# Retiming of the CIN kernel: X operand staged in PSUM, coefficient moves and transposes moved earlier, smaller weight loads, PE warm-up, padded context matmul

A Trainium2 kernel in raw Bass, reviewed for correctness before it was run.

## The reference

~~~python
import numpy as np
import jax
import jax.numpy as jnp
def _softmax(x, axis=-1):
    return jax.nn.softmax(x, axis=axis)
def _gelu(x):
    return jax.nn.gelu(x, approximate=True)
def _silu(x):
    return jax.nn.silu(x)
def _sigmoid(x):
    return jax.nn.sigmoid(x)
def _layernorm(x, axis=-1, eps=1e-05):
    m = jnp.mean(x, axis=axis, keepdims=True)
    v = jnp.var(x, axis=axis, keepdims=True)
    return (x - m) / jnp.sqrt(v + eps)
def _scatter_add(tgt, idx, src, axis=0):
    return tgt.at[idx].add(src)
def _segment_sum(src, seg, n):
    return jax.ops.segment_sum(src, seg, n)
kernel_name = 'mk_dlrm_tower_d1_rec_r8_039e06'
def setup_inputs(seed: int=0):
    np.random.seed(seed)
    _w = jnp.asarray
    def _rec_inputs():
        import jax
        import jax.numpy as jnp
        _tk = jax.random.key(seed)
        dense_ctx = jax.random.normal(jax.random.fold_in(_tk, 190), (512, 16), jnp.float32)
        ids = jnp.stack([jax.random.randint(jax.random.fold_in(_tk, 200 + f), (512,), 0, v, jnp.int32) for f, v in enumerate([125000, 1000, 1250, 125000, 12500, 1000, 1000, 1250, 12500, 1250, 1250, 125000, 1250, 1250, 1000, 1250, 12500, 1000, 1000, 1250, 1000, 12500, 1250, 12500, 12500, 1250, 1250, 1000, 12500, 1250, 1250, 1000])], axis=1)
        tbl_0 = 0.05 * jax.random.normal(jax.random.fold_in(_tk, 500 + 0), (125000, 64), jnp.float32)
        tbl_1 = 0.05 * jax.random.normal(jax.random.fold_in(_tk, 500 + 1), (1000, 64), jnp.float32)
        tbl_2 = 0.05 * jax.random.normal(jax.random.fold_in(_tk, 500 + 2), (1250, 64), jnp.float32)
        tbl_3 = 0.05 * jax.random.normal(jax.random.fold_in(_tk, 500 + 3), (125000, 64), jnp.float32)
        tbl_4 = 0.05 * jax.random.normal(jax.random.fold_in(_tk, 500 + 4), (12500, 64), jnp.float32)
        tbl_5 = 0.05 * jax.random.normal(jax.random.fold_in(_tk, 500 + 5), (1000, 64), jnp.float32)
        tbl_6 = 0.05 * jax.random.normal(jax.random.fold_in(_tk, 500 + 6), (1000, 64), jnp.float32)
        tbl_7 = 0.05 * jax.random.normal(jax.random.fold_in(_tk, 500 + 7), (1250, 64), jnp.float32)
        tbl_8 = 0.05 * jax.random.normal(jax.random.fold_in(_tk, 500 + 8), (12500, 64), jnp.float32)
        tbl_9 = 0.05 * jax.random.normal(jax.random.fold_in(_tk, 500 + 9), (1250, 64), jnp.float32)
        tbl_10 = 0.05 * jax.random.normal(jax.random.fold_in(_tk, 500 + 10), (1250, 64), jnp.float32)
        tbl_11 = 0.05 * jax.random.normal(jax.random.fold_in(_tk, 500 + 11), (125000, 64), jnp.float32)
        tbl_12 = 0.05 * jax.random.normal(jax.random.fold_in(_tk, 500 + 12), (1250, 64), jnp.float32)
        tbl_13 = 0.05 * jax.random.normal(jax.random.fold_in(_tk, 500 + 13), (1250, 64), jnp.float32)
        tbl_14 = 0.05 * jax.random.normal(jax.random.fold_in(_tk, 500 + 14), (1000, 64), jnp.float32)
        tbl_15 = 0.05 * jax.random.normal(jax.random.fold_in(_tk, 500 + 15), (1250, 64), jnp.float32)
        tbl_16 = 0.05 * jax.random.normal(jax.random.fold_in(_tk, 500 + 16), (12500, 64), jnp.float32)
        tbl_17 = 0.05 * jax.random.normal(jax.random.fold_in(_tk, 500 + 17), (1000, 64), jnp.float32)
        tbl_18 = 0.05 * jax.random.normal(jax.random.fold_in(_tk, 500 + 18), (1000, 64), jnp.float32)
        tbl_19 = 0.05 * jax.random.normal(jax.random.fold_in(_tk, 500 + 19), (1250, 64), jnp.float32)
        tbl_20 = 0.05 * jax.random.normal(jax.random.fold_in(_tk, 500 + 20), (1000, 64), jnp.float32)
        tbl_21 = 0.05 * jax.random.normal(jax.random.fold_in(_tk, 500 + 21), (12500, 64), jnp.float32)
        tbl_22 = 0.05 * jax.random.normal(jax.random.fold_in(_tk, 500 + 22), (1250, 64), jnp.float32)
        tbl_23 = 0.05 * jax.random.normal(jax.random.fold_in(_tk, 500 + 23), (12500, 64), jnp.float32)
        tbl_24 = 0.05 * jax.random.normal(jax.random.fold_in(_tk, 500 + 24), (12500, 64), jnp.float32)
        tbl_25 = 0.05 * jax.random.normal(jax.random.fold_in(_tk, 500 + 25), (1250, 64), jnp.float32)
        tbl_26 = 0.05 * jax.random.normal(jax.random.fold_in(_tk, 500 + 26), (1250, 64), jnp.float32)
        tbl_27 = 0.05 * jax.random.normal(jax.random.fold_in(_tk, 500 + 27), (1000, 64), jnp.float32)
        tbl_28 = 0.05 * jax.random.normal(jax.random.fold_in(_tk, 500 + 28), (12500, 64), jnp.float32)
        tbl_29 = 0.05 * jax.random.normal(jax.random.fold_in(_tk, 500 + 29), (1250, 64), jnp.float32)
        tbl_30 = 0.05 * jax.random.normal(jax.random.fold_in(_tk, 500 + 30), (1250, 64), jnp.float32)
        tbl_31 = 0.05 * jax.random.normal(jax.random.fold_in(_tk, 500 + 31), (1000, 64), jnp.float32)
        _rk = jax.random.fold_in(_tk, 7)
        W_top1 = 0.0606339 * jax.random.normal(jax.random.fold_in(_tk, 801), (272, 512), jnp.float32)
        W_top2 = 0.0441942 * jax.random.normal(jax.random.fold_in(_tk, 802), (512, 256), jnp.float32)
        W_top3 = 0.0625 * jax.random.normal(jax.random.fold_in(_tk, 803), (256, 1), jnp.float32)
        b_top1 = jnp.zeros((512,), jnp.float32)
        b_top2 = jnp.zeros((256,), jnp.float32)
        return (dense_ctx, ids, tbl_0, tbl_1, tbl_2, tbl_3, tbl_4, tbl_5, tbl_6, tbl_7, tbl_8, tbl_9, tbl_10, tbl_11, tbl_12, tbl_13, tbl_14, tbl_15, tbl_16, tbl_17, tbl_18, tbl_19, tbl_20, tbl_21, tbl_22, tbl_23, tbl_24, tbl_25, tbl_26, tbl_27, tbl_28, tbl_29, tbl_30, tbl_31, W_top1, b_top1, W_top2, b_top2, W_top3)
    dense_ctx, ids, tbl_0, tbl_1, tbl_2, tbl_3, tbl_4, tbl_5, tbl_6, tbl_7, tbl_8, tbl_9, tbl_10, tbl_11, tbl_12, tbl_13, tbl_14, tbl_15, tbl_16, tbl_17, tbl_18, tbl_19, tbl_20, tbl_21, tbl_22, tbl_23, tbl_24, tbl_25, tbl_26, tbl_27, tbl_28, tbl_29, tbl_30, tbl_31, W_top1, b_top1, W_top2, b_top2, W_top3 = _rec_inputs()
    def _L0_rec_setup():
        import jax, jax.numpy as jnp
        import numpy as np
        NUM_COLS = 32
        EMBED_DIM = 64
        LAYER_DIMS = [128, 128]
        BATCH = 1024
        def _cin_layer(X, prev_x, W, b):
            bsz, m, d = X.shape
            h = prev_x.shape[1]
            x_i = jnp.einsum('bmd,bhd->bmhd', X, prev_x).reshape(bsz, m * h, d)
            x_i = jnp.einsum('oc,bcd->bod', W, x_i) + b[None, :, None]
            return x_i
        key = jax.random.key(seed)
        k_x, k_w0, k_w1 = jax.random.split(key, 3)
        X = jax.random.normal(k_x, (BATCH, NUM_COLS, EMBED_DIM), dtype=jnp.float32)
        in0 = NUM_COLS * NUM_COLS
        in1 = NUM_COLS * LAYER_DIMS[0]
        W0 = jax.random.normal(k_w0, (LAYER_DIMS[0], in0), dtype=jnp.float32) * (1.0 / np.sqrt(in0))
        b0 = jnp.zeros((LAYER_DIMS[0],), dtype=jnp.float32)
        W1 = jax.random.normal(k_w1, (LAYER_DIMS[1], in1), dtype=jnp.float32) * (1.0 / np.sqrt(in1))
        b1 = jnp.zeros((LAYER_DIMS[1],), dtype=jnp.float32)
        return {'X': X, 'W0': W0, 'b0': b0, 'W1': W1, 'b1': b1}
    _L0_rec_all = _L0_rec_setup()
    _L0_rec_in = {k: v for k, v in _L0_rec_all.items() if k in ('W0', 'b0', 'W1', 'b1')}
    del _L0_rec_all
    return {'dense_ctx': dense_ctx, 'ids': ids, 'tbl_0': tbl_0, 'tbl_1': tbl_1, 'tbl_2': tbl_2, 'tbl_3': tbl_3, 'tbl_4': tbl_4, 'tbl_5': tbl_5, 'tbl_6': tbl_6, 'tbl_7': tbl_7, 'tbl_8': tbl_8, 'tbl_9': tbl_9, 'tbl_10': tbl_10, 'tbl_11': tbl_11, 'tbl_12': tbl_12, 'tbl_13': tbl_13, 'tbl_14': tbl_14, 'tbl_15': tbl_15, 'tbl_16': tbl_16, 'tbl_17': tbl_17, 'tbl_18': tbl_18, 'tbl_19': tbl_19, 'tbl_20': tbl_20, 'tbl_21': tbl_21, 'tbl_22': tbl_22, 'tbl_23': tbl_23, 'tbl_24': tbl_24, 'tbl_25': tbl_25, 'tbl_26': tbl_26, 'tbl_27': tbl_27, 'tbl_28': tbl_28, 'tbl_29': tbl_29, 'tbl_30': tbl_30, 'tbl_31': tbl_31, 'W_top1': W_top1, 'b_top1': b_top1, 'W_top2': W_top2, 'b_top2': b_top2, 'W_top3': W_top3, 'L0_rec_W0': _L0_rec_in['W0'], 'L0_rec_b0': _L0_rec_in['b0'], 'L0_rec_W1': _L0_rec_in['W1'], 'L0_rec_b1': _L0_rec_in['b1']}
def reference(dense_ctx, ids, tbl_0, tbl_1, tbl_2, tbl_3, tbl_4, tbl_5, tbl_6, tbl_7, tbl_8, tbl_9, tbl_10, tbl_11, tbl_12, tbl_13, tbl_14, tbl_15, tbl_16, tbl_17, tbl_18, tbl_19, tbl_20, tbl_21, tbl_22, tbl_23, tbl_24, tbl_25, tbl_26, tbl_27, tbl_28, tbl_29, tbl_30, tbl_31, W_top1, b_top1, W_top2, b_top2, W_top3, L0_rec_W0, L0_rec_b0, L0_rec_W1, L0_rec_b1):
    import jax
    import jax.numpy as jnp
    def _L0_rec_ref(X, W0, b0, W1, b1):
        import jax, jax.numpy as jnp
        import numpy as np
        NUM_COLS = 32
        EMBED_DIM = 64
        LAYER_DIMS = [128, 128]
        BATCH = 1024
        def _cin_layer(X, prev_x, W, b):
            bsz, m, d = X.shape
            h = prev_x.shape[1]
            x_i = jnp.einsum('bmd,bhd->bmhd', X, prev_x).reshape(bsz, m * h, d)
            x_i = jnp.einsum('oc,bcd->bod', W, x_i) + b[None, :, None]
            return x_i
        prev_x = X
        cin_outs = []
        for W, b in ((W0, b0), (W1, b1)):
            x_i = _cin_layer(X, prev_x, W, b)
            cin_outs.append(x_i.sum(axis=2))
            prev_x = x_i
        return jnp.concatenate(cin_outs, axis=1)
    e = jnp.stack([tbl_0[ids[:, 0]], tbl_1[ids[:, 1]], tbl_2[ids[:, 2]], tbl_3[ids[:, 3]], tbl_4[ids[:, 4]], tbl_5[ids[:, 5]], tbl_6[ids[:, 6]], tbl_7[ids[:, 7]], tbl_8[ids[:, 8]], tbl_9[ids[:, 9]], tbl_10[ids[:, 10]], tbl_11[ids[:, 11]], tbl_12[ids[:, 12]], tbl_13[ids[:, 13]], tbl_14[ids[:, 14]], tbl_15[ids[:, 15]], tbl_16[ids[:, 16]], tbl_17[ids[:, 17]], tbl_18[ids[:, 18]], tbl_19[ids[:, 19]], tbl_20[ids[:, 20]], tbl_21[ids[:, 21]], tbl_22[ids[:, 22]], tbl_23[ids[:, 23]], tbl_24[ids[:, 24]], tbl_25[ids[:, 25]], tbl_26[ids[:, 26]], tbl_27[ids[:, 27]], tbl_28[ids[:, 28]], tbl_29[ids[:, 29]], tbl_30[ids[:, 30]], tbl_31[ids[:, 31]]], axis=1)
    z = _L0_rec_ref(e, L0_rec_W0, L0_rec_b0, L0_rec_W1, L0_rec_b1)
    z = z.reshape(z.shape[0], -1)
    h = jnp.concatenate([z, dense_ctx], axis=1)
    h = jnp.maximum(h @ W_top1 + b_top1, 0.0)
    h = jnp.maximum(h @ W_top2 + b_top2, 0.0)
    y = h @ W_top3
    return y
_drawn_inputs = setup_inputs
def setup_inputs(seed=0):
    import zlib
    import numpy as np
    out = dict(_drawn_inputs(seed))
    spreads = {'b_top1': (0.0, 0.507),
     'b_top2': (0.0, 0.559),
     'L0_rec_b0': (0.0, 0.1),
     'L0_rec_b1': (0.0, 0.1)}
    factors = {'tbl_0': 8.0,
     'tbl_1': 8.0,
     'tbl_2': 8.0,
     'tbl_3': 8.0,
     'tbl_4': 8.0,
     'tbl_5': 8.0,
     'tbl_6': 8.0,
     'tbl_7': 8.0,
     'tbl_8': 8.0,
     'tbl_9': 8.0,
     'tbl_10': 8.0,
     'tbl_11': 8.0,
     'tbl_12': 8.0,
     'tbl_13': 8.0,
     'tbl_14': 8.0,
     'tbl_15': 8.0,
     'tbl_16': 8.0,
     'tbl_17': 8.0,
     'tbl_18': 8.0,
     'tbl_19': 8.0,
     'tbl_20': 8.0,
     'tbl_21': 8.0,
     'tbl_22': 8.0,
     'tbl_23': 8.0,
     'tbl_24': 8.0,
     'tbl_25': 8.0,
     'tbl_26': 8.0,
     'tbl_27': 8.0,
     'tbl_28': 8.0,
     'tbl_29': 8.0,
     'tbl_30': 8.0,
     'tbl_31': 8.0,
     'L0_rec_W0': 8.0,
     'L0_rec_W1': 5.523,
     'dense_ctx': 3.219}
    for name, (base, spread) in spreads.items():
        noise = np.random.default_rng([zlib.crc32(name.encode()), seed]).standard_normal(out[name].shape)
        drawn = base * np.exp(spread * noise) if base else spread * noise
        out[name] = jnp.asarray(drawn.astype(out[name].dtype))
    for name, factor in factors.items():
        out[name] = (out[name] * factor).astype(out[name].dtype)
    return out
~~~

## The kernel before

This version passed the check below.

~~~python
from contextlib import ExitStack
import numpy as np
import concourse.bass as bass
from concourse import mybir
B, F, DE, H = 512, 32, 64, 128
P = 128
NC = B // P
HF = F // 2
NS = HF // 2
NX = HF * HF
NBK = 2 * NS
BW = HF + 4
NP = NBK * BW
NQ = 4
CW = NP // NQ
TB = HF + 1
NT = NBK // NQ * TB
NN = NT + 1
BP = P // 2
KB = 4
NK = BP // KB
NJ = NK // 2
KP = 2 * KB
XW = HF + NS
PPS = 2
F1, F2 = 512, 256
DC = 16
NG = 8
NDT = (NN + 3) // 4
VORDER = [*[("cross", m) for m in range(HF, F)], *[("near", m) for m in range(HF)],
          *[("cross", m) for m in range(HF)], *[("near", m) for m in range(HF, F)]]
DSTART = (0, 0, 0, 0, 0, 5, 10, 14, NDT)
XPAIR = {j: j - 1 for j in range(1, NG)}
TILES, AHEAD, BEHIND = (7, 7, 7, 7, 7, 6, 0, 0), 16, 20
GFIELDS = (5, 4, 4, 4, 4, 4, 4, 3)
LAYER = {6: "h1", 7: "h2"}
def gather_group(f):
    return max(f - 1, 0) // 4
def coefficient_groups(j):
    return range(DSTART[j], DSTART[j + 1])
def bank_uses():
    uses = [("x", 0, g) for g in range(NG)]
    for c in range(NC):
        for j in range(NJ):
            if c == 0:
                uses += [("d", 0, n) for n in coefficient_groups(j)]
            elif j in LAYER:
                uses.append((LAYER[j], c - 1, 0))
            if c < NC - 1 and j in XPAIR:
                uses.append(("x", c + 1, XPAIR[j]))
        if c:
            uses.append(("y", c - 1, 0))
        if c < NC - 1:
            uses.append(("x", c + 1, NG - 1))
    return uses
def build(nc, ids, tables, near_a, near_b, cross_a, cross_b, w1t, w0z, b0, b1, ctxt, wt1, bt1, wt2, bt2, wt3, out):
    f32, i32 = mybir.dt.float32, mybir.dt.int32
    ALU, ACT = mybir.AluOpType, mybir.ActivationFunctionType
    with ExitStack() as ctx:
        def sb(name, shape, dt=f32):
            return ctx.enter_context(nc.sbuf_tensor(name, shape, dt))
        def sem(name):
            return ctx.enter_context(nc.semaphore(name))
        xt_n, u_n = BP * 2 * XW, CW * P
        U_AT = 2 * xt_n
        D_AT = U_AT + u_n
        MAIN_N = U_AT + 2 * u_n
        main = sb("main", [P, MAIN_N])
        XT = main[:, 0:U_AT].rearrange("p (c b m) -> p c b m", c=2, m=2 * XW)
        U = main[:, U_AT:MAIN_N].rearrange("p (c n h b) -> p c n h b", c=2, h=2, b=BP)
        W1T = main[:, U_AT:U_AT + F * H].rearrange("p (m o) -> p m o", m=F)
        near_at = U_AT + F * H
        NEAR, NEAR_B = [main[:, near_at + i * NQ * NN:near_at + (i + 1) * NQ * NN].rearrange("p (q n) -> p q n", q=NQ)
                        for i in range(2)]
        cross_at = near_at + 2 * NQ * NN
        CROSS, CROSS_B = [main[:, cross_at + i * NX:cross_at + (i + 1) * NX] for i in range(2)]
        assert cross_at + 2 * NX <= D_AT and NN <= CW
        D = main[:, D_AT:D_AT + NN * P].rearrange("p (n q m) -> p n q m", q=NQ, m=F)
        coef = sb("coef", [P, NN * H])
        DT = coef[:, :].rearrange("p (n o) -> p n o", o=H)
        FX = coef[:, 0:F * NX].rearrange("p (m n) -> p m n", m=F)
        def in_main(at, dims):
            return bass.AP(main[:, 0:1].tensor, at, [[MAIN_N, P]] + dims)
        def in_fx(at, dims):
            return bass.AP(coef[:, 0:1].tensor, at, [[NN * H, P]] + dims)
        PP = sb("PP", [P, PPS, KP, NP])
        W0Z = sb("W0Z", [P, 8, H])
        ZT = sb("ZT", [P, 2, P])
        XG = sb("XG", [P, F + 1, DE])
        WT1, WT1C, WT2 = sb("WT1", [P, 2, F1]), sb("WT1C", [DC, F1]), sb("WT2", [P, 4, F2])
        H1, H2, Y = sb("H1", [P, 4, P]), sb("H2", [P, 2, P]), sb("Y", [1, B])
        CTX = sb("CTX", [DC, B])
        ident = sb("ident", [P, P])
        idx = sb("idx", [P, NC, F], i32)
        b0s, b1s = sb("b0s", [P, 1]), sb("b1s", [P, 1])
        b64 = sb("b64", [P, 2])
        bt1s, bt2s, wt3s = sb("bt1s", [P, 4]), sb("bt2s", [P, 2]), sb("wt3s", [P, 2])
        psum = ctx.enter_context(nc.psum_tensor("psum", [P, 8, 512], f32))
        bank = [psum[:, i, :] for i in range(8)]
        ids_in, cross_in, near_in, small_in = sem("ids_in"), sem("cross_in"), sem("near_in"), sem("small_in")
        w1_in = [sem(f"w1_in{i}") for i in range(4)]
        w0z_in, mlp_in = sem("w0z_in"), sem("mlp_in")
        id_zero, id_done = sem("id_zero"), sem("id_done")
        gathered = [sem(f"gathered{i}") for i in range(NG)]
        zeroed = sem("zeroed")
        cross_sum, near_sum, b_sum = sem("cross_sum"), sem("near_sum"), sem("b_sum")
        v_mm, v_ev = sem("v_mm"), sem("v_ev")
        moved = sem("moved")
        dt_mm = sem("dt_mm")
        pair_act, pair_dve = sem("pair_act"), sem("pair_dve")
        x_mm = sem("x_mm")
        xt_full, wrapped = sem("xt_full"), sem("wrapped")
        pp_ready, e_ready = sem("pp_ready"), sem("e_ready")
        t_mm, u_ev = sem("t_mm"), sem("u_ev")
        z_mm, z_ev = sem("z_mm"), sem("z_ev")
        h1_mm, h1_ev, h2_mm, h2_ev = sem("h1_mm"), sem("h1_ev"), sem("h2_mm"), sem("h2_ev")
        y_mm, y_ev, out_done = sem("y_mm"), sem("y_ev"), sem("out_done")
        pair_uses = bank_uses()
        pair_bank, pair_out, counts = {}, {}, {pair_act: 0, pair_dve: 0}
        for i, use in enumerate(pair_uses):
            by = pair_dve if use[0] == "d" and use[2] % 2 else pair_act
            counts[by] += 1
            pair_bank[use] = 4 + i % 2
            pair_out[use] = by, counts[by]
        pair_before = dict(zip(pair_uses[2:], pair_uses))
        def coefficient_slot(n):
            return coef[:, 4 * n * H:min(4 * n + 4, NN) * H]
        block = ctx.enter_context(nc.Block())
        @block.sync
        def _(sp):
            sp.dma_start(idx[:, :, :], ids).then_inc(ids_in, 16)
            sp.dma_start(CROSS, cross_a).then_inc(cross_in, 16)
            sp.dma_start(CROSS_B, cross_b).then_inc(cross_in, 16)
            for i in (2, 3, 0, 1):
                sp.dma_start(W1T[:, 8 * i:8 * i + 8, :], w1t[:, 8 * i:8 * i + 8, :]).then_inc(w1_in[i], 16)
            sp.dma_start(W0Z[:, :, :], w0z).then_inc(w0z_in, 16)
            sp.dma_start(WT1[:, :, :], wt1[0:2 * P, :].rearrange("(k p) n -> p k n", p=P)).then_inc(mlp_in, 16)
            sp.dma_start(WT1C[:, :], wt1[2 * P:, :]).then_inc(mlp_in, 16)
            sp.dma_start(WT2[:, :, :], wt2.rearrange("(k p) n -> p k n", p=P)).then_inc(mlp_in, 16)
            sp.wait_ge(y_ev, 1)
            sp.dma_start(out.rearrange("b o -> o b"), Y[:, :]).then_inc(out_done, 16)
            sp.wait_ge(out_done, 16)
        @block.gpsimd
        def _(pool):
            pool.memset(ident[:, :], 0.0).then_inc(id_zero, 1)
            pool.wait_ge(id_zero, 1)
            pool.affine_select(out=ident[:, :], in_=ident[:, :], compare_op=ALU.not_equal, fill=1.0, base=0,
                               pattern=[[-1, P]], channel_multiplier=1).then_inc(id_done, 1)
            pool.wait_ge(ids_in, 16)
            for c in range(NC):
                if c:
                    pool.wait_ge(wrapped, c)
                for f in range(F):
                    g = gather_group(f)
                    if c and f == sum(GFIELDS[:g]):
                        pool.wait_ge(gathered[g], 16 * GFIELDS[g] * c)
                    if c and f % 4 == 0:
                        pool.wait_ge(x_mm, NG * (c - 1) + f // 4 + 1)
                    pool.indirect_dma_start(
                        out=XG[:, f, :], out_offset=None, in_=tables[f],
                        in_offset=bass.IndirectOffsetOnAxis(ap=idx[:, c, f:f + 1], axis=0),
                    ).then_inc(gathered[g], 16)
        @block.vector
        def _(dve):
            v = nc.vector
            dve.wait_ge(cross_in, 32)
            v.tensor_tensor(CROSS, CROSS, CROSS_B, ALU.add).then_inc(cross_sum, 1)
            ends = PP[:, :, :, :].rearrange("p s b (n w) -> p (s b) n w", w=BW)
            v.memset(ends[:, :, 0:1, BW - 1], 1.0).then_inc(zeroed, 1)
            v.memset(ends[:, :, 1:NBK, BW - 1], 0.0).then_inc(zeroed, 1)
            v.memset(NEAR[:, 1:NQ, NT:NN], 0.0).then_inc(zeroed, 1)
            dve.wait_ge(near_in, 48)
            for q, n in ((0, HF), (1, 0)):
                v.tensor_tensor(NEAR[:, q::2, n:NT], NEAR[:, q::2, n:NT], NEAR_B[:, q::2, n:NT], ALU.add).then_inc(near_sum, 1)
            dve.wait_ge(small_in, 96)
            v.tensor_scalar_mul(b64[:, 0:1], b0s[:, :], float(DE)).then_inc(b_sum, 1)
            v.tensor_scalar_mul(b64[:, 1:2], b1s[:, :], float(DE)).then_inc(b_sum, 1)
            def move(half, second):
                m0, base = (0, HF * NX) if half else (HF, 0)
                turn = 1 if half else -1
                for s in range(1 if second else 0, NS + 1):
                    if s == NS:
                        parts = (0, 4), (4, NS)
                    else:
                        cut = HF - s if half else s
                        parts = (0, cut), (cut, HF)
                    for j0, j1 in parts:
                        if j1 == j0:
                            continue
                        if s == NS:
                            q, n, step = 2 * half + j0 // 4, HF, TB
                        else:
                            q, n, step = 2 * half + s // 4, s % 4 * TB + j0, 1
                        d = in_main(D_AT + n * P + q * F + m0, [[step * P, j1 - j0], [1, HF]])
                        other = (j0 + turn * s) % HF
                        off = base + (other * NX + j0 * HF if second else j0 * NX + other * HF)
                        last = v.tensor_tensor(d, d, in_fx(off, [[NX + HF, j1 - j0], [1, HF]]), ALU.add)
                        if (s, j1) == (NS, NS):
                            last.then_inc(moved, 1)
                        yield
            def moves(half):
                yield from move(half, False)
                dve.wait_ge(moved, 3 - 2 * half)
                yield from move(half, True)
            def wrap_field(c):
                dve.wait_ge(gathered[0], 16 * GFIELDS[0] * (c + 1))
                v.tensor_copy(XG[:, F, :], XG[:, 0, :]).then_inc(wrapped, 1)
            def coefficients_out(n):
                if pair_out["d", 0, n][0] is pair_dve:
                    dve.wait_ge(dt_mm, n + 1)
                    slot = coefficient_slot(n)
                    v.tensor_copy(slot, bank[pair_bank["d", 0, n]][:, 0:slot.shape[1]]).then_inc(pair_dve, 1)
            dve.wait_ge(v_ev, F)
            for _ in moves(1):
                pass
            wrap_field(0)
            def repeat(c):
                dve.wait_ge(*pair_out["x", c, NG - 1])
                at = (c % 2) * xt_n
                v.tensor_copy(in_main(at, [[2 * XW, BP], [NS + F, 2], [1, NS]]),
                              in_main(at + HF, [[2 * XW, BP], [NS, 2], [1, NS]])).then_inc(xt_full, 1)
                dve.wait_ge(xt_full, c + 1)
            def products(c, j):
                n = NJ * c + j
                if n >= PPS:
                    dve.wait_ge(t_mm, 2 * (n - PPS + 1))
                pp = PP[:, n % PPS].rearrange("p b (s w) -> p b s w", w=BW)
                x0 = (c % 2) * xt_n + KP * j * 2 * XW + NS
                for g in range(2):
                    at = x0 + g * HF
                    v.tensor_tensor(pp[:, :, g * NS:(g + 1) * NS, 0:HF],
                                    in_main(at, [[2 * XW, KP], [0, NS], [1, HF]]),
                                    in_main(at, [[2 * XW, KP], [2 * g - 1, NS], [1, HF]]), ALU.mult)
                x = XT[:, c % 2, KP * j:KP * j + KP, NS:NS + F].rearrange("p b (g m) -> p b g m", g=2)
                v.tensor_tensor(pp[:, :, :, HF].rearrange("p b (g m) -> p b g m", g=2),
                                x[:, :, :, 0:NS], x[:, :, :, NS:HF], ALU.mult).then_inc(pp_ready, 1)
            rest = moves(0)
            for c in range(NC):
                repeat(c)
                for j in range(NJ):
                    products(c, j)
                    if c == 0 and j == 1:
                        dve.wait_ge(v_ev, 2 * F)
                    if c == 0 and j:
                        for _ in range(11):
                            next(rest, None)
                        for n in coefficient_groups(j - 1):
                            coefficients_out(n)
                    if j == NJ - 3 and c < NC - 1:
                        wrap_field(c + 1)
                if c == 0:
                    for n in coefficient_groups(NJ - 1):
                        coefficients_out(n)
            for k in (1, 3):
                dve.wait_ge(h1_mm, 4 * (NC - 1) + k + 1)
                v.tensor_scalar(H1[:, k, :], bank[k][:, 0:P], bt1s[:, k:k + 1], 0.0, ALU.add, ALU.max).then_inc(h1_ev, 1)
            dve.wait_ge(h2_mm, 2 * NC)
            v.tensor_scalar(H2[:, 1, :], bank[5][:, 0:P], bt2s[:, 1:2], 0.0, ALU.add, ALU.max).then_inc(h2_ev, 1)
        @block.scalar
        def _(act):
            a = nc.scalar
            def copy(dst, src):
                return a.activation(dst, src, ACT.Copy)
            for dst, src in ((NEAR[:, :, 0:NT], near_a), (NEAR_B[:, :, 0:NT], near_b), (NEAR[:, 0, NT:NN], b0)):
                act.dma_start(dst, src).then_inc(near_in, 16)
            for dst, src in ((b0s[:, :], b0), (b1s[:, :], b1), (bt1s[:, :], bt1), (bt2s[:, :], bt2),
                             (wt3s[:, :], wt3), (CTX[:, :], ctxt)):
                act.dma_start(dst, src).then_inc(small_in, 16)
            for n, (what, m) in enumerate(VORDER):
                act.wait_ge(v_mm, n + 1)
                src = bank[n % 4]
                if what == "near":
                    copy(D[:, :, :, m].rearrange("p n q -> p q n"),
                         src[:, 0:NQ * NN].rearrange("p (q n) -> p q n", q=NQ)).then_inc(v_ev, 1)
                elif m < HF:
                    copy(FX[:, m, :], src[:, 0:NX]).then_inc(v_ev, 1)
                else:
                    copy(FX[:, m, :].rearrange("p (j a) -> p a j", a=HF),
                         src[:, 0:NX].rearrange("p (a j) -> p a j", a=HF)).then_inc(v_ev, 1)
            def dt_out(n):
                if pair_out["d", 0, n][0] is pair_act:
                    act.wait_ge(dt_mm, n + 1)
                    slot = coefficient_slot(n)
                    copy(slot, bank[pair_bank["d", 0, n]][:, 0:slot.shape[1]]).then_inc(pair_act, 1)
            def x_out(c, g):
                act.wait_ge(x_mm, NG * c + g + 1)
                src = bank[pair_bank["x", c, g]].rearrange("p (m b) -> p b m", m=4)
                xt = XT[:, c % 2]
                at = NS + 4 * g
                copy(xt[0:64, :, at:at + 4], src[0:64, 0:BP, :])
                n = 4 if g < NG - 1 else 3
                last = copy(xt[64:128, :, at + 1:at + 1 + n], src[64:128, BP:P, 0:n])
                if n == 3:
                    last = copy(xt[64:128, :, NS:NS + 1], src[64:128, BP:P, 3:4])
                last.then_inc(pair_act, 1)
            def e_columns(n):
                c, j = divmod(n, NJ)
                act.wait_ge(*pair_out["x", c, NG - 1])
                if n >= PPS:
                    act.wait_ge(t_mm, 2 * (n - PPS + 1))
                copy(PP[:, n % PPS].rearrange("p b (s w) -> p b s w", w=BW)[:, :, :, HF + 1:HF + 3],
                     XT[:, c % 2, KP * j:KP * j + KP, NS:NS + F].rearrange("p b (s w) -> p b s w", w=2)).then_inc(e_ready, 1)
            for g in range(NG):
                x_out(0, g)
            e_columns(0)
            e_columns(1)
            act.wait_ge(b_sum, 2)
            def moments_out(c, k):
                n = NK * c + k
                act.wait_ge(t_mm, n + 1)
                if c == 1 and k == 0:
                    act.wait_ge(dt_mm, NDT)
                if c >= 2 and k == 0:
                    act.wait_ge(z_mm, c - 1)
                copy(U[:, c % 2, :, :, KB * k:KB * k + KB].rearrange("p n h i -> p h n i"),
                     psum[:, 2 * (n % 2):2 * (n % 2) + 2, 0:KB * CW].rearrange("p h (i n) -> p h n i", i=KB)).then_inc(u_ev, 1)
            def z_out(c):
                act.wait_ge(z_mm, c + 1)
                a.activation(ZT[:, 1, :], bank[6][:, 0:P], ACT.Identity, bias=b64[:, 1:2]).then_inc(z_ev, 1)
                a.activation(ZT[:, 0, :], bank[7][:, 0:P], ACT.Identity, bias=b64[:, 0:1]).then_inc(z_ev, 1)
            def layer_out(c, layer):
                src = bank[pair_bank[layer, c, 0]]
                if layer == "h1":
                    act.wait_ge(h1_mm, 4 * (c + 1))
                    for k in range(4):
                        last = a.activation(H1[:, k, :], src[:, k * P:k * P + P], ACT.Relu, bias=bt1s[:, k:k + 1])
                elif layer == "h2":
                    act.wait_ge(h2_mm, 2 * (c + 1))
                    for n in range(2):
                        last = a.activation(H2[:, n, :], src[:, n * P:n * P + P], ACT.Relu, bias=bt2s[:, n:n + 1])
                else:
                    act.wait_ge(y_mm, c + 1)
                    last = copy(Y[:, P * c:P * c + P], src[0:1, 0:P])
                last.then_inc(pair_act, 1)
            for c in range(NC):
                for j in range(NJ):
                    moments_out(c, 2 * j)
                    moments_out(c, 2 * j + 1)
                    if j < NJ - 2:
                        e_columns(NJ * c + j + 2)
                    if c == 0:
                        for n in coefficient_groups(j):
                            dt_out(n)
                    elif j in LAYER:
                        layer_out(c - 1, LAYER[j])
                    if c and j == 5:
                        z_out(c - 1)
                    if c < NC - 1 and j in XPAIR:
                        x_out(c + 1, XPAIR[j])
                if c:
                    layer_out(c - 1, "y")
                if c < NC - 1:
                    x_out(c + 1, NG - 1)
                    e_columns(NJ * (c + 1))
                    e_columns(NJ * (c + 1) + 1)
            z_out(NC - 1)
            for k in (0, 2):
                act.wait_ge(h1_mm, 4 * (NC - 1) + k + 1)
                a.activation(H1[:, k, :], bank[k][:, 0:P], ACT.Relu, bias=bt1s[:, k:k + 1]).then_inc(h1_ev, 1)
            act.wait_ge(h2_mm, 2 * (NC - 1) + 1)
            a.activation(H2[:, 0, :], bank[4][:, 0:P], ACT.Relu, bias=bt2s[:, 0:1]).then_inc(h2_ev, 1)
            act.wait_ge(y_mm, NC)
            copy(Y[:, B - P:B], bank[6][0:1, 0:P]).then_inc(y_ev, 1)
        @block.tensor
        def _(pe):
            mm, transpose = nc.tensor.matmul, nc.tensor.transpose
            for n, (what, m) in enumerate(VORDER):
                if n == 0:
                    pe.wait_ge(cross_sum, 1)
                if n == HF:
                    pe.wait_ge(near_sum, 2)
                    pe.wait_ge(zeroed, 3)
                if n < F and m % 8 == 0:
                    pe.wait_ge(w1_in[m // 8], 16)
                if n >= 4:
                    pe.wait_ge(v_ev, n - 3)
                pairs = CROSS if what == "cross" else NEAR.rearrange("p q n -> p (q n)")
                mm(bank[n % 4][:, 0:pairs.shape[1]], W1T[:, m, :], pairs, start=True, stop=True).then_inc(v_mm, 1)
            def coefficients(n):
                pe.wait_ge(*pair_out[pair_before["d", 0, n]])
                if n == 0:
                    pe.wait_ge(moved, 4)
                to = bank[pair_bank["d", 0, n]]
                for i in range(min(4, NN - 4 * n)):
                    last = transpose(to[:, i * P:(i + 1) * P], D[:, 4 * n + i].rearrange("p q m -> p (q m)"), ident[:, :])
                last.then_inc(dt_mm, 1)
            def x_group(c, g):
                pe.wait_ge(gathered[g], 16 * GFIELDS[g] * (c + 1))
                if g == NG - 1:
                    pe.wait_ge(wrapped, c + 1)
                if (use := ("x", c, g)) in pair_before:
                    pe.wait_ge(*pair_out[pair_before[use]])
                for i in range(4):
                    last = transpose(bank[pair_bank[use]][:, i * P:(i + 1) * P],
                                     XG[:, 4 * g + i:4 * g + i + 2, :].rearrange("p f d -> p (f d)"), ident[:, :])
                last.then_inc(x_mm, 1)
            pe.wait_ge(id_done, 1)
            for g in range(NG):
                x_group(0, g)
            def moments(c, k):
                n = NK * c + k
                if k % 2 == 0:
                    pe.wait_ge(pp_ready, n // 2 + 1)
                    pe.wait_ge(e_ready, n // 2 + 1)
                if n == 0:
                    pe.wait_ge(v_ev, 2 * F)
                if n >= 2:
                    pe.wait_ge(u_ev, n - 1)
                for i in range(KB):
                    for q in range(NQ):
                        for h in range(2):
                            lo = BP * h
                            last = mm(bank[2 * (n % 2) + h][F * q:F * q + F, i * CW:i * CW + CW],
                                      XT[lo:lo + BP, c % 2, KB * k + i, NS:NS + F],
                                      PP[lo:lo + BP, n // 2 % PPS, k % 2 * KB + i, q * CW:q * CW + CW], start=True, stop=True)
                last.then_inc(t_mm, 1)
            def contract(c):
                if c:
                    pe.wait_ge(z_ev, 2 * c)
                z1, z0 = bank[6][:, 0:P], bank[7][:, 0:P]
                pe.wait_ge(u_ev, NK * (c + 1))
                if c == 0:
                    pe.wait_ge(w0z_in, 16)
                for n in range(8):
                    mm(z0, W0Z[:, n, :], U[:, c % 2, n // 2 * BW + TB + n % 2].rearrange("p h b -> p (h b)"),
                       start=n == 0, stop=n == 7)
                    yield
                for n in range(NN):
                    if c == 0 and n % 4 == 0:
                        pe.wait_ge(*pair_out["d", 0, n // 4])
                    at = n // TB * BW + n % TB if n < NT else BW - 1
                    last = mm(z1, DT[:, n, :], U[:, c % 2, at].rearrange("p h b -> p (h b)"), start=n == 0, stop=n == NN - 1)
                    if n == NN - 1:
                        last.then_inc(z_mm, 1)
                    yield
            def context(c, k, to):
                mm(to, WT1C[:, k * P:k * P + P], CTX[:, P * c:P * c + P], start=True, stop=False)
            def layer_1(k, to):
                cols = slice(k * P, (k + 1) * P)
                mm(to, WT1[:, 0, cols], ZT[:, 0, :], start=False, stop=False)
                mm(to, WT1[:, 1, cols], ZT[:, 1, :], start=False, stop=True).then_inc(h1_mm, 1)
            def layer_2(n, to):
                for k in range(4):
                    last = mm(to, WT2[:, k, n * P:(n + 1) * P], H1[:, k, :], start=k == 0, stop=k == 3)
                last.then_inc(h2_mm, 1)
            def layer_3(to):
                for k in range(2):
                    last = mm(to, wt3s[:, k:k + 1], H2[:, k, :], start=k == 0, stop=k == 1)
                last.then_inc(y_mm, 1)
            def layers(c, layer):
                to = bank[pair_bank[layer, c, 0]]
                pe.wait_ge(*pair_out[pair_before[layer, c, 0]])
                if layer == "h1":
                    pe.wait_ge(z_ev, 2 * (c + 1))
                    pe.wait_ge(mlp_in, 48)
                    for k in range(4):
                        context(c, k, to[:, k * P:k * P + P])
                        layer_1(k, to[:, k * P:k * P + P])
                elif layer == "h2":
                    pe.wait_ge(*pair_out["h1", c, 0])
                    for n in range(2):
                        layer_2(n, to[:, n * P:n * P + P])
                else:
                    pe.wait_ge(*pair_out["h2", c, 0])
                    layer_3(to[0:1, 0:P])
            tiles = iter(())
            for c in range(NC):
                for j in range(NJ):
                    moments(c, 2 * j)
                    moments(c, 2 * j + 1)
                    for _ in range(TILES[j]):
                        next(tiles, None)
                    if c == 0:
                        for n in coefficient_groups(j):
                            coefficients(n)
                    elif j in LAYER:
                        layers(c - 1, LAYER[j])
                    if c < NC - 1 and j in XPAIR:
                        x_group(c + 1, XPAIR[j])
                tiles = contract(c)
                if c < NC - 1:
                    for _ in range(AHEAD):
                        next(tiles)
                if c:
                    layers(c - 1, "y")
                if c < NC - 1:
                    x_group(c + 1, NG - 1)
                    for _ in range(BEHIND):
                        next(tiles)
            for _ in tiles:
                pass
            pe.wait_ge(u_ev, NK * NC)
            for k in range(4):
                context(NC - 1, k, bank[k][:, 0:P])
            pe.wait_ge(z_ev, 2 * NC)
            for k in range(4):
                layer_1(k, bank[k][:, 0:P])
            pe.wait_ge(h1_ev, 4)
            for n in range(2):
                layer_2(n, bank[4 + n][:, 0:P])
            pe.wait_ge(h2_ev, 2)
            layer_3(bank[6][0:1, 0:P])
def kernel(**inputs):
    import concourse.bacc as bacc
    from concourse.bass_utils import run_bass_kernel_spmd
    a = {n: np.asarray(x) for n, x in inputs.items()}
    w0 = a["L0_rec_W0"].reshape(H, F, F)
    i, j = [], []
    for q in range(NQ):
        g = q // 2
        for block in range(4):
            s = 4 * (q % 2) + block
            for n, shift in [(n, s) for n in range(HF)] + [(s, NS)]:
                i.append(HF * g + n)
                j.append(HF * g + (n + (shift if g else -shift)) % HF)
    arrays = {
        "ids": a["ids"].reshape(NC, P, F).transpose(1, 0, 2),
        **{f"tbl_{f}": a[f"tbl_{f}"] for f in range(F)},
        "near_a": w0[:, i, j].reshape(H, NQ, NT), "near_b": w0[:, j, i].reshape(H, NQ, NT),
        "cross_a": w0[:, :HF, HF:].reshape(H, NX), "cross_b": w0[:, HF:, :HF].transpose(0, 2, 1).reshape(H, NX),
        "w1t": a["L0_rec_W1"].reshape(H, F, H).transpose(2, 1, 0),
        "w0z": w0.reshape(H, F, 4, 8).transpose(2, 1, 3, 0).reshape(P, 8, H),
        "b0": a["L0_rec_b0"].reshape(H, 1), "b1": a["L0_rec_b1"].reshape(H, 1),
        "ctxt": a["dense_ctx"].T, "wt1": a["W_top1"], "bt1": a["b_top1"].reshape(4, P).T,
        "wt2": a["W_top2"], "bt2": a["b_top2"].reshape(2, P).T, "wt3": a["W_top3"].reshape(2, P).T,
    }
    arrays = {n: np.ascontiguousarray(x) for n, x in arrays.items()}
    nc = bacc.Bacc("TRN2", target_bir_lowering=False, num_devices=1)
    d = {n: nc.dram_tensor(f"in_{n}", x.shape, mybir.dt.from_np(x.dtype), kind="ExternalInput").ap()
         for n, x in arrays.items()}
    out = nc.dram_tensor("out", (B, 1), mybir.dt.float32, kind="ExternalOutput").ap()
    build(nc, d["ids"], [d[f"tbl_{f}"] for f in range(F)], d["near_a"], d["near_b"], d["cross_a"], d["cross_b"],
          d["w1t"], d["w0z"], d["b0"], d["b1"], d["ctxt"], d["wt1"], d["bt1"], d["wt2"], d["bt2"], d["wt3"], out)
    r = run_bass_kernel_spmd(nc, [{f"in_{n}": x for n, x in arrays.items()}], core_ids=[0])
    return r.results[0]["out"]
~~~

## The change

The change shortens the start-up and keeps the engines busier. ScalarE copies each eight-row slice of X into PSUM bank 7 (`XP`), so VectorE reads one product operand from PSUM and the other from SBUF; z0 moves beside z1 in bank 6 to free that bank. All coefficient moves now finish before the first products, so the coefficient transposes spread over all eight steps of chunk 0, and the first step's products are published in two halves so that the PE can start sooner. W1 arrives in eight pieces, the PE runs ten warm-up matmuls, and the context contraction is zero-padded to 128 rows.

~~~diff
--- before.py
+++ after.py
@@ -28,11 +28,12 @@
 NG = 8
 NDT = (NN + 3) // 4
 VORDER = [*[("cross", m) for m in range(HF, F)], *[("near", m) for m in range(HF)],
           *[("cross", m) for m in range(HF)], *[("near", m) for m in range(HF, F)]]
-DSTART = (0, 0, 0, 0, 0, 5, 10, 14, NDT)
+DSTART = (0, 2, 4, 7, 9, 11, 13, 16, NDT)
+WARM = 10
 XPAIR = {j: j - 1 for j in range(1, NG)}
-TILES, AHEAD, BEHIND = (7, 7, 7, 7, 7, 6, 0, 0), 16, 20
+TILES, AHEAD, BEHIND = (8, 8, 8, 7, 7, 7, 0, 0), 20, 12
 GFIELDS = (5, 4, 4, 4, 4, 4, 4, 3)
 LAYER = {6: "h1", 7: "h2"}
 def gather_group(f):
     return max(f - 1, 0) // 4
@@ -86,32 +87,35 @@
         PP = sb("PP", [P, PPS, KP, NP])
         W0Z = sb("W0Z", [P, 8, H])
         ZT = sb("ZT", [P, 2, P])
         XG = sb("XG", [P, F + 1, DE])
-        WT1, WT1C, WT2 = sb("WT1", [P, 2, F1]), sb("WT1C", [DC, F1]), sb("WT2", [P, 4, F2])
+        WT1, WT1C, WT2 = sb("WT1", [P, 2, F1]), sb("WT1C", [P, F1]), sb("WT2", [P, 4, F2])
         H1, H2, Y = sb("H1", [P, 4, P]), sb("H2", [P, 2, P]), sb("Y", [1, B])
-        CTX = sb("CTX", [DC, B])
+        CTX = sb("CTX", [P, B])
         ident = sb("ident", [P, P])
         idx = sb("idx", [P, NC, F], i32)
         b0s, b1s = sb("b0s", [P, 1]), sb("b1s", [P, 1])
         b64 = sb("b64", [P, 2])
         bt1s, bt2s, wt3s = sb("bt1s", [P, 4]), sb("bt2s", [P, 2]), sb("wt3s", [P, 2])
         psum = ctx.enter_context(nc.psum_tensor("psum", [P, 8, 512], f32))
         bank = [psum[:, i, :] for i in range(8)]
+        XP = bank[7][:, 0:KP * F].rearrange("p (b m) -> p b m", m=F)
+        def in_xp(at, dims):
+            return bass.AP(psum[:, 0, 0:1].tensor, 7 * 512 + at, [[8 * 512, P]] + dims)
         ids_in, cross_in, near_in, small_in = sem("ids_in"), sem("cross_in"), sem("near_in"), sem("small_in")
-        w1_in = [sem(f"w1_in{i}") for i in range(4)]
+        w1_in = [sem(f"w1_in{i}") for i in range(8)]
         w0z_in, mlp_in = sem("w0z_in"), sem("mlp_in")
         id_zero, id_done = sem("id_zero"), sem("id_done")
         gathered = [sem(f"gathered{i}") for i in range(NG)]
-        zeroed = sem("zeroed")
+        zeroed, padded = sem("zeroed"), sem("padded")
         cross_sum, near_sum, b_sum = sem("cross_sum"), sem("near_sum"), sem("b_sum")
         v_mm, v_ev = sem("v_mm"), sem("v_ev")
         moved = sem("moved")
         dt_mm = sem("dt_mm")
         pair_act, pair_dve = sem("pair_act"), sem("pair_dve")
         x_mm = sem("x_mm")
         xt_full, wrapped = sem("xt_full"), sem("wrapped")
-        pp_ready, e_ready = sem("pp_ready"), sem("e_ready")
+        pp_ready, e_ready, xp_ready = sem("pp_ready"), sem("e_ready"), sem("xp_ready")
         t_mm, u_ev = sem("t_mm"), sem("u_ev")
         z_mm, z_ev = sem("z_mm"), sem("z_ev")
         h1_mm, h1_ev, h2_mm, h2_ev = sem("h1_mm"), sem("h1_ev"), sem("h2_mm"), sem("h2_ev")
         y_mm, y_ev, out_done = sem("y_mm"), sem("y_ev"), sem("out_done")
@@ -130,13 +134,14 @@
         def _(sp):
             sp.dma_start(idx[:, :, :], ids).then_inc(ids_in, 16)
             sp.dma_start(CROSS, cross_a).then_inc(cross_in, 16)
             sp.dma_start(CROSS_B, cross_b).then_inc(cross_in, 16)
-            for i in (2, 3, 0, 1):
-                sp.dma_start(W1T[:, 8 * i:8 * i + 8, :], w1t[:, 8 * i:8 * i + 8, :]).then_inc(w1_in[i], 16)
+            for i in (5, 6, 7, 0, 1, 2, 3):
+                sp.dma_start(W1T[:, 4 * i:4 * i + 4, :], w1t[:, 4 * i:4 * i + 4, :]).then_inc(w1_in[i], 16)
             sp.dma_start(W0Z[:, :, :], w0z).then_inc(w0z_in, 16)
             sp.dma_start(WT1[:, :, :], wt1[0:2 * P, :].rearrange("(k p) n -> p k n", p=P)).then_inc(mlp_in, 16)
-            sp.dma_start(WT1C[:, :], wt1[2 * P:, :]).then_inc(mlp_in, 16)
+            sp.wait_ge(padded, 2)
+            sp.dma_start(WT1C[0:DC, :], wt1[2 * P:, :]).then_inc(mlp_in, 16)
             sp.dma_start(WT2[:, :, :], wt2.rearrange("(k p) n -> p k n", p=P)).then_inc(mlp_in, 16)
             sp.wait_ge(y_ev, 1)
             sp.dma_start(out.rearrange("b o -> o b"), Y[:, :]).then_inc(out_done, 16)
             sp.wait_ge(out_done, 16)
@@ -162,8 +167,10 @@
                     ).then_inc(gathered[g], 16)
         @block.vector
         def _(dve):
             v = nc.vector
+            v.memset(CTX[:, :], 0.0).then_inc(padded, 1)
+            v.memset(WT1C[:, :], 0.0).then_inc(padded, 1)
             dve.wait_ge(cross_in, 32)
             v.tensor_tensor(CROSS, CROSS, CROSS_B, ALU.add).then_inc(cross_sum, 1)
             ends = PP[:, :, :, :].rearrange("p s b (n w) -> p (s b) n w", w=BW)
             v.memset(ends[:, :, 0:1, BW - 1], 1.0).then_inc(zeroed, 1)
@@ -213,38 +220,45 @@
             dve.wait_ge(v_ev, F)
             for _ in moves(1):
                 pass
             wrap_field(0)
-            def repeat(c):
-                dve.wait_ge(*pair_out["x", c, NG - 1])
-                at = (c % 2) * xt_n
-                v.tensor_copy(in_main(at, [[2 * XW, BP], [NS + F, 2], [1, NS]]),
-                              in_main(at + HF, [[2 * XW, BP], [NS, 2], [1, NS]])).then_inc(xt_full, 1)
-                dve.wait_ge(xt_full, c + 1)
+            dve.wait_ge(v_ev, 2 * F)
+            for _ in moves(0):
+                pass
+            def repeat(c, b0, b1):
+                if b0 == 0:
+                    dve.wait_ge(*pair_out["x", c, NG - 1])
+                at = (c % 2) * xt_n + b0 * 2 * XW
+                v.tensor_copy(in_main(at, [[2 * XW, b1 - b0], [NS + F, 2], [1, NS]]),
+                              in_main(at + HF, [[2 * XW, b1 - b0], [NS, 2], [1, NS]])).then_inc(xt_full, 1)
+                dve.wait_ge(xt_full, 2 * c + (1 if b0 == 0 else 2))
             def products(c, j):
                 n = NJ * c + j
                 if n >= PPS:
                     dve.wait_ge(t_mm, 2 * (n - PPS + 1))
+                dve.wait_ge(xp_ready, n + 1)
                 pp = PP[:, n % PPS].rearrange("p b (s w) -> p b s w", w=BW)
-                x0 = (c % 2) * xt_n + KP * j * 2 * XW + NS
-                for g in range(2):
-                    at = x0 + g * HF
-                    v.tensor_tensor(pp[:, :, g * NS:(g + 1) * NS, 0:HF],
-                                    in_main(at, [[2 * XW, KP], [0, NS], [1, HF]]),
-                                    in_main(at, [[2 * XW, KP], [2 * g - 1, NS], [1, HF]]), ALU.mult)
-                x = XT[:, c % 2, KP * j:KP * j + KP, NS:NS + F].rearrange("p b (g m) -> p b g m", g=2)
-                v.tensor_tensor(pp[:, :, :, HF].rearrange("p b (g m) -> p b g m", g=2),
-                                x[:, :, :, 0:NS], x[:, :, :, NS:HF], ALU.mult).then_inc(pp_ready, 1)
-            rest = moves(0)
+                parts = 1 if j else 2
+                nb = KP // parts
+                for i in range(parts):
+                    lo = nb * i
+                    x0 = (c % 2) * xt_n + (KP * j + lo) * 2 * XW + NS
+                    for g in range(2):
+                        at = x0 + g * HF
+                        v.tensor_tensor(pp[:, lo:lo + nb, g * NS:(g + 1) * NS, 0:HF],
+                                        in_xp(lo * F + g * HF, [[F, nb], [0, NS], [1, HF]]),
+                                        in_main(at, [[2 * XW, nb], [2 * g - 1, NS], [1, HF]]), ALU.mult)
+                    x = XT[:, c % 2, KP * j + lo:KP * j + lo + nb, NS:NS + F].rearrange("p b (g m) -> p b g m", g=2)
+                    v.tensor_tensor(pp[:, lo:lo + nb, :, HF].rearrange("p b (g m) -> p b g m", g=2),
+                                    XP[:, lo:lo + nb, :].rearrange("p b (g m) -> p b g m", g=2)[:, :, :, 0:NS],
+                                    x[:, :, :, NS:HF], ALU.mult).then_inc(pp_ready, 2 // parts)
             for c in range(NC):
-                repeat(c)
+                repeat(c, 0, KP)
                 for j in range(NJ):
                     products(c, j)
-                    if c == 0 and j == 1:
-                        dve.wait_ge(v_ev, 2 * F)
+                    if j == 0:
+                        repeat(c, KP, BP)
                     if c == 0 and j:
-                        for _ in range(11):
-                            next(rest, None)
                         for n in coefficient_groups(j - 1):
                             coefficients_out(n)
                     if j == NJ - 3 and c < NC - 1:
                         wrap_field(c + 1)
@@ -260,13 +274,16 @@
         def _(act):
             a = nc.scalar
             def copy(dst, src):
                 return a.activation(dst, src, ACT.Copy)
+            act.dma_start(W1T[:, HF:HF + 4, :], w1t[:, HF:HF + 4, :]).then_inc(w1_in[4], 16)
             for dst, src in ((NEAR[:, :, 0:NT], near_a), (NEAR_B[:, :, 0:NT], near_b), (NEAR[:, 0, NT:NN], b0)):
                 act.dma_start(dst, src).then_inc(near_in, 16)
             for dst, src in ((b0s[:, :], b0), (b1s[:, :], b1), (bt1s[:, :], bt1), (bt2s[:, :], bt2),
-                             (wt3s[:, :], wt3), (CTX[:, :], ctxt)):
+                             (wt3s[:, :], wt3)):
                 act.dma_start(dst, src).then_inc(small_in, 16)
+            act.wait_ge(padded, 2)
+            act.dma_start(CTX[0:DC, :], ctxt).then_inc(small_in, 16)
             for n, (what, m) in enumerate(VORDER):
                 act.wait_ge(v_mm, n + 1)
                 src = bank[n % 4]
                 if what == "near":
@@ -292,8 +309,15 @@
                 last = copy(xt[64:128, :, at + 1:at + 1 + n], src[64:128, BP:P, 0:n])
                 if n == 3:
                     last = copy(xt[64:128, :, NS:NS + 1], src[64:128, BP:P, 3:4])
                 last.then_inc(pair_act, 1)
+            def x_copy(n):
+                c, j = divmod(n, NJ)
+                act.wait_ge(*pair_out["x", c, NG - 1])
+                act.wait_ge(x_mm, NG * (c + 1))
+                if n:
+                    act.wait_ge(pp_ready, 2 * n)
+                copy(XP, XT[:, c % 2, KP * j:KP * j + KP, NS:NS + F]).then_inc(xp_ready, 1)
             def e_columns(n):
                 c, j = divmod(n, NJ)
                 act.wait_ge(*pair_out["x", c, NG - 1])
                 if n >= PPS:
@@ -301,10 +325,12 @@
                 copy(PP[:, n % PPS].rearrange("p b (s w) -> p b s w", w=BW)[:, :, :, HF + 1:HF + 3],
                      XT[:, c % 2, KP * j:KP * j + KP, NS:NS + F].rearrange("p b (s w) -> p b s w", w=2)).then_inc(e_ready, 1)
             for g in range(NG):
                 x_out(0, g)
+            x_copy(0)
             e_columns(0)
             e_columns(1)
+            x_copy(1)
             act.wait_ge(b_sum, 2)
             def moments_out(c, k):
                 n = NK * c + k
                 act.wait_ge(t_mm, n + 1)
@@ -316,9 +342,9 @@
                      psum[:, 2 * (n % 2):2 * (n % 2) + 2, 0:KB * CW].rearrange("p h (i n) -> p h n i", i=KB)).then_inc(u_ev, 1)
             def z_out(c):
                 act.wait_ge(z_mm, c + 1)
                 a.activation(ZT[:, 1, :], bank[6][:, 0:P], ACT.Identity, bias=b64[:, 1:2]).then_inc(z_ev, 1)
-                a.activation(ZT[:, 0, :], bank[7][:, 0:P], ACT.Identity, bias=b64[:, 0:1]).then_inc(z_ev, 1)
+                a.activation(ZT[:, 0, :], bank[6][:, P:2 * P], ACT.Identity, bias=b64[:, 0:1]).then_inc(z_ev, 1)
             def layer_out(c, layer):
                 src = bank[pair_bank[layer, c, 0]]
                 if layer == "h1":
                     act.wait_ge(h1_mm, 4 * (c + 1))
@@ -336,8 +362,9 @@
                 for j in range(NJ):
                     moments_out(c, 2 * j)
                     moments_out(c, 2 * j + 1)
                     if j < NJ - 2:
+                        x_copy(NJ * c + j + 2)
                         e_columns(NJ * c + j + 2)
                     if c == 0:
                         for n in coefficient_groups(j):
                             dt_out(n)
@@ -350,10 +377,12 @@
                 if c:
                     layer_out(c - 1, "y")
                 if c < NC - 1:
                     x_out(c + 1, NG - 1)
+                    x_copy(NJ * (c + 1))
                     e_columns(NJ * (c + 1))
                     e_columns(NJ * (c + 1) + 1)
+                    x_copy(NJ * (c + 1) + 1)
             z_out(NC - 1)
             for k in (0, 2):
                 act.wait_ge(h1_mm, 4 * (NC - 1) + k + 1)
                 a.activation(H1[:, k, :], bank[k][:, 0:P], ACT.Relu, bias=bt1s[:, k:k + 1]).then_inc(h1_ev, 1)
@@ -363,16 +392,19 @@
             copy(Y[:, B - P:B], bank[6][0:1, 0:P]).then_inc(y_ev, 1)
         @block.tensor
         def _(pe):
             mm, transpose = nc.tensor.matmul, nc.tensor.transpose
+            pe.wait_ge(id_done, 1)
+            for _ in range(WARM):
+                mm(bank[7][:, 0:P], ident[:, :], ident[:, :], start=True, stop=True)
             for n, (what, m) in enumerate(VORDER):
                 if n == 0:
                     pe.wait_ge(cross_sum, 1)
                 if n == HF:
                     pe.wait_ge(near_sum, 2)
                     pe.wait_ge(zeroed, 3)
-                if n < F and m % 8 == 0:
-                    pe.wait_ge(w1_in[m // 8], 16)
+                if n < F and m % 4 == 0:
+                    pe.wait_ge(w1_in[m // 4], 16)
                 if n >= 4:
                     pe.wait_ge(v_ev, n - 3)
                 pairs = CROSS if what == "cross" else NEAR.rearrange("p q n -> p (q n)")
                 mm(bank[n % 4][:, 0:pairs.shape[1]], W1T[:, m, :], pairs, start=True, stop=True).then_inc(v_mm, 1)
@@ -393,15 +425,14 @@
                 for i in range(4):
                     last = transpose(bank[pair_bank[use]][:, i * P:(i + 1) * P],
                                      XG[:, 4 * g + i:4 * g + i + 2, :].rearrange("p f d -> p (f d)"), ident[:, :])
                 last.then_inc(x_mm, 1)
-            pe.wait_ge(id_done, 1)
             for g in range(NG):
                 x_group(0, g)
             def moments(c, k):
                 n = NK * c + k
+                pe.wait_ge(pp_ready, n + 1)
                 if k % 2 == 0:
-                    pe.wait_ge(pp_ready, n // 2 + 1)
                     pe.wait_ge(e_ready, n // 2 + 1)
                 if n == 0:
                     pe.wait_ge(v_ev, 2 * F)
                 if n >= 2:
@@ -416,9 +447,9 @@
                 last.then_inc(t_mm, 1)
             def contract(c):
                 if c:
                     pe.wait_ge(z_ev, 2 * c)
-                z1, z0 = bank[6][:, 0:P], bank[7][:, 0:P]
+                z1, z0 = bank[6][:, 0:P], bank[6][:, P:2 * P]
                 pe.wait_ge(u_ev, NK * (c + 1))
                 if c == 0:
                     pe.wait_ge(w0z_in, 16)
                 for n in range(8):
~~~

## The check

The check is the build for the chip, then a run in the instruction-level simulator with its race detector on. The run must end, and the outputs must be finite and agree with the reference within bounds. The ways it can end:

A. it passes
B. a data race: two accesses to the same memory (SBUF, PSUM or DRAM) that nothing orders, a PSUM bank conflict among them
C. a semaphore race: a wait that different increments can meet, or an increment or clear that is not ordered with a wait and can change what the wait sees
D. deadlock or hang: instructions wait on each other for ever, whether the build finds the cycle, the simulator stops, or the run times out
E. NaN or inf turns up in an output or on the way
F. wrong values: finite, but they differ from the reference by more than the check allows
G. a read of memory that was never written or still holds another tile's data, or an access out of bounds
H. the build refuses the kernel: no space, an operand or instruction that the hardware rules do not allow, or a check of the builder such as low-precision accumulation
I. the chip stops the program with an error

## The review, before the run

**XP in bank 7 (new, single slot).** ACT writes it in `x_copy(n)` and DVE reads it in `products`. DVE waits `xp_ready, n + 1`, and ACT waits `pp_ready, 2 * n` before overwriting. Each product step adds exactly 2: two parts of 1 at j=0, otherwise one part of 2. So 2n means every read of slice n-1 is done. The calls run 0, 1, 2…31 in order, with no slice skipped at chunk edges. The warm-up matmuls also write bank 7. They precede `x_mm` in PE order, and ACT waits `x_mm, NG * (c + 1)`. With z0 gone, nothing else touches bank 7.

**pp_ready on the PE.** `moments` waits n+1. At j=0 the first half raises the count to 16c+1 and covers b 0–3, which is what k=0 reads. The second half covers b 4–7. At j>0 one +2 meets both waits. Only DVE increments it, in order.

**z0 and z1 share bank 6.** The eight z0 matmuls finish before z1's `start=n == 0` clears the written-bits. The Trainium skill's "PSUM — Partial Sum Buffer" says such a start clears bits and leaves data, so the finished z0 sum survives. The h1 and h2 layers already pack finished groups this way. Reuse is held by `pe.wait_ge(z_ev, 2 * c)`.

**Tile counts.** There are 8+69=77 tiles. 20+12 plus 8+8+8+7+7+7=45 gives 77, so `z_mm` rises at j=5, where `z_out(c - 1)` waits for it.

**Deadlock over banks 4 and 5.** `bank_uses` follows the PE's issue order with the new `DSTART`. Tight cases:
- j=2: x(1,1) needs d5, evacuated by DVE after products(0,3). That needs `x_copy(3)` from ACT's j=1 and t_mm≥4, both already past.
- j=6: d15 needs d13, evacuated after products(0,7). That needs `x_copy(7)` from ACT's j=5 and t_mm≥12, both past.
- j=7: d16 needs d15 (DVE), d17 needs x(1,5), and x(1,6) needs d16. All are reachable.
- ACT's `x_copy(n+2)` needs products(n+1), which needs only t_mm≥2n and `x_copy(n+1)`. There is no cycle.
- At a chunk's end, `x_copy(8(c+1)+1)` needs products(c+1,0). Its x evacuation and its own XP copy precede that wait.

**Moves.** `moved` goes 1, 2, 3, 4, with waits at 1 and 3 inside and 4 on the PE. `dve.wait_ge(v_ev, 2 * F)` covers the inputs of moves(0). FX is fully read before any DT slot is written. U's second half still waits `dt_mm, NDT`.

**Split repeat.** `xt_full` gets two increments per chunk, with waits 2c+1 and 2c+2. The first call covers b 0–7, all that products(c,0) reads. `repeat(c, KP, BP)` writes columns 0–7 and 40–47 while ACT may read 8–39, which are disjoint. The earlier version ran `e_columns` beside `repeat` in the same way.

**Padding.** Both memsets lead the DVE stream, and both DMAs wait `padded, 2`. The counts still hold: small_in is 5+1 transfers = 96 and mlp_in is 48. Rows 16–127 are zero on both operands. CTX reaches the PE through small_in, b_sum and u_ev.

**W1.** Indices 5, 6, 7, 0–3 go on SP and 4 on ACT, each with its own semaphore. The waits at m%4==0 cover all eight.

**Shapes.** `in_xp` uses partition step 4096 and offset 3584+lo·32+16g, matching XP's `[8,32]` layout. DVE has one PSUM input per instruction, and all operands are fp32. Partial-partition CTX and WT1C allocations already reserved their bytes on all partitions, so SBUF use does not grow.

**Numerics.** The products and their order are unchanged apart from an fp32 copy and added zeros.

**Least trusted place:** `then_inc(pp_ready, 2 // parts)`, a compute increment of 2, together with PE waits on odd values that such an increment jumps over. The wait is greater-or-equal and has a single producer, so it is sound if the builder accepts the increment. The incrementing instruction is the third of its part, so no wait sits directly before it.

Chances: A 0.86, B 0.04, C 0.02, D 0.02, E 0.005, F 0.02, G 0.005, H 0.025, I 0.005.

Forecast: A

## The result

The version passed the check. It also gave the right result on a Trainium2 chip.

## Which parts matter

Each of these was run through the same check:

- the change without its part at lines 217 to 264 (from `def repeat(c):`) of the kernel before: deadlocked ("DeadlockException: Deadlock detected! / simulate(): machine quiescent with 45 timeline(s) still parked — deadlock: /   core 0 I-1444: parked on DeviceAcquire { device: Engine { engine: PE, component: WAIT_STAGE }, role: OTHER, parts: DeviceParts { mask: 65535, mode: 0 } }")

## Why

The riskiest addition is `XP`, one slot in PSUM bank 7 that ScalarE fills and VectorE reads.
- **Filling before reading.** VectorE waits `dve.wait_ge(xp_ready, n + 1)`.
- **Reading before refilling.** ScalarE waits `act.wait_ge(pp_ready, 2 * n)`. Each step adds exactly two to `pp_ready`: two parts of one at j=0, else one part of two. So 2n is reached only after slice n-1 has been read. A wait of `n` there would let ScalarE overwrite a slice still being read (not run).
- **Other users of the bank.** The warm-up matmuls come first on the PE, before the transposes that raise `x_mm`. z0 has left for bank 6.

The same semaphore serves the PE. `pe.wait_ge(pp_ready, n + 1)` needs one for k=0 and two for k=1, relative to the step. If the later steps added one instead of two, the k=1 wait of step 1 would want 4 when steps 0 and 1 had given only 3. Step 2 could not lift it: step 0's copy-ahead `x_copy(2)` would also want 4 with 3 given, and `products(0,2)` would want that copy (not run).

z0 and z1 now share bank 6. z0 finishes before z1's `start=n == 0`. By the Trainium skill's "PSUM — Partial Sum Buffer", a start clears the bank's written-bits and leaves its data, so the finished sum stays. Interleaving the two groups would make z0 overwrite its partial sum (not run).

The earlier `DSTART` makes the PE transpose d0 and d1 in step 0, and `coefficients(0)` waits for `moved` 4. VectorE therefore runs all of `moves(0)` before the first products.

The part left out, lines 217 to 264, deadlocks. It holds the VectorE edits from `def repeat(c):` on. Its end reaches the place just before line 264 where the change inserts `act.dma_start(W1T[:, HF:HF + 4, :], w1t[:, HF:HF + 4, :]).then_inc(w1_in[4], 16)`. At least three things can then stop it.
1. If that insertion is left out too, nothing raises `w1_in[4]`, because the SP loop skips 4. The PE's first `VORDER` matmul (m=16) waits on it for ever.
2. With that load present, the PE in step 0 reaches `coefficients(0)` and waits for `moved` 4. VectorE, after `products(0, 1)`, has done 11 of the 33 operations of `moves(0)` and stands at `coefficients_out(1)`, waiting for `dt_mm` 2. Each holds what the other needs.
3. With old VectorE counts of one per step, the PE at n=3 wants `pp_ready` 4 after three increments. `products(0,3)`, which would give the fourth, wants `t_mm` 4, and the PE has given 3.

The tool message names a parked PE wait and not its semaphore, so the run shows only that the part is needed. It does not separate these causes.

Other places, from the code:
- `padded` orders both memsets before the two DMAs into rows 0–15. Without the memsets the matmul would read unwritten rows (not run).
- `xt_full` gets two increments per chunk against waits of 2c+1 and 2c+2.
- The tile totals, 20+12+45=77, finish `z_mm` at j=5, where ScalarE first needs it.

No run shows whether the warm-up, the smaller loads or the split first step gain time.

## On a chip

Here the chip run also gave the right result, which is shown only as an outcome, with no timing. A simulator pass in general leaves hardware timing open, such as whether ten warm-up matmuls release the PE clock; the Trainium skill's "TensorE: Matmul & The Clock Gate" says that depends on a free-running activity window. Nothing shown measures it.

## The review in hindsight

The forecast was right. The deciding steps were the count that every product step adds exactly two to `pp_ready`, and the walk through the bank 4 and 5 turns under the new `DSTART`. The first closes both the overwriting of `XP` and the PE's odd-valued waits. The second closes the deadlocks over those two banks.

Two lines of it were thinner than their conclusion. "`moved` goes 1, 2, 3, 4, with waits at 1 and 3 inside and 4 on the PE" checks the values but not when they arrive. The point is that `coefficients(0)` now sits in step 0, so `moves(0)` must end before VectorE reaches `coefficients_out(1)`. With the old eleven operations per step the same counts would have locked.

Also, "needs only t_mm≥2n and `x_copy(n+1)`" passes over the `coefficients_out` waits that stand between product steps in chunk 0. Those are met, because the PE issues each group before the next step's moments, so the conclusion holds.

The least trusted place, an increment of two with odd waits jumped over, was accepted by the build and met by the greater-or-equal waits.

## What to carry to other kernels

When a change alters how much a semaphore is raised, recount every wait on every engine that uses it. When a change moves consumers earlier, check also that their producers were moved earlier in the producing engine's own order, since correct totals can still lock. When a load is split among engines, make sure each piece's semaphore has exactly one issuer. When a leave-one-out run drops several coupled edits, read it as proof that the group is needed, not as proof of one cause.
